# A change to a kernel

A Trainium2 kernel in raw Bass. Each change is traced through the code before it is run; then its result is given, and at the end why.

## The inputs

From the reference program:

~~~python
kernel_name = 'mk_xattn_seq_d2_seqx_r8_27a5d9'
~~~

The reference program's inputs, by name, type and shape:

~~~text
x: float32 [32, 64, 512]
ctx_4096: float32 [32, 64, 512]
mask_Bx1x4096_ff1: float32 [32, 1, 512]
L0_xattn_Wq: float32 [512, 512]
L0_xattn_Aq: float32 [512, 16]
L0_xattn_Bq: float32 [16, 512]
L0_xattn_Wk: float32 [512, 128]
L0_xattn_Ak: float32 [512, 16]
L0_xattn_Bk: float32 [16, 128]
L0_xattn_Wv: float32 [512, 128]
L0_xattn_Av: float32 [512, 16]
L0_xattn_Bv: float32 [16, 128]
L0_xattn_Wo: float32 [512, 512]
L0_xattn_Ao: float32 [512, 16]
L0_xattn_Bo: float32 [16, 512]
L1_xattn_W_in: float32 [192, 64]
L1_xattn_b_in: float32 [192]
L1_xattn_W_out: float32 [64, 64]
L1_xattn_b_out: float32 [64]
~~~

## The kernel

This version passes the check below. Parts that the changes do not touch are left out, as marked.

~~~python
from contextlib import ExitStack
import concourse.bass as bass
from concourse import mybir
F32 = mybir.dt.float32
F32R = mybir.dt.float32r
BF16 = mybir.dt.bfloat16
ACT = mybir.ActivationFunctionType
ALU = mybir.AluOpType
AX_X = mybir.AxisListType.X
N, S, H = 32, 64, 512
PAIRS = N // 2
P = 128
KT = H // P
NKV, REP, HD = 8, 4, 16
R = 16
CH, NC, NH1, HD1 = 64, 8, 8, 8
QD = 32
SCALE0 = HD ** -0.5
SCALE1 = HD1 ** -0.5
LORA = 2.0
EPS = 1e-5
PARTS = 3
MROWS = 32 * PARTS
UNITS1, UNITS0 = NC, 4
UNITS = UNITS1 + UNITS0
RING = 4
LOWS = 16
LOW = LOWS * P + 2 * P + 2 * H
CONSTS = 24 + QD + S
SROWS = 3 * QD
def low_factors(t, n):
    a = t[:, n * P:(n + 1) * P]
    right = LOWS * P
    if n < 2 * KT:
        return a, t[:, right + (n % 2) * P:right + (n % 2 + 1) * P], P
    right += 2 * P + (0 if n < 3 * KT else H)
    return a, t[:, right:right + H], H
def build(nc, xT, xn, cT, cn, mask, wq, wkv, wo, low, w1, consts, folds, fold1, ones1, b1v, w1bias, out):
    with ExitStack() as ctx:
        def sb(name, shape, dt=F32):
            return ctx.enter_context(nc.sbuf_tensor(name, shape, dt))
        def ps(name, dt=F32):
            return ctx.enter_context(nc.psum_tensor(name, [P, H], dt))
        def sem(name):
            return ctx.enter_context(nc.semaphore(name))
        masked_dram = nc.dram_tensor("masked_rows", (PAIRS, 2 * NC, 2, 2 * CH), BF16, kind="Internal").ap()
        k0_dram = nc.dram_tensor("k0_parts", (2, P, 2 * S), F32, kind="Internal").ap()
        q0_dram = nc.dram_tensor("q0_parts", (2, P, REP * 2 * S), F32, kind="Internal").ap()
        wq_sb = sb("wq_sb", [P, KT, REP, P])
        wkv_sb = sb("wkv_sb", [P, KT, 2, P])
        wo_sb = sb("wo_sb", [P, REP, H])
        woh = sb("woh", [P, REP, H], F32R)
        wol = sb("wol", [P, REP, H], F32R)
        low_sb = sb("low_sb", [P, LOW])
        w1_sb = sb("w1_sb", [P, 3, P])
        consts_sb = sb("consts_sb", [P, CONSTS])
        b1v_sb = sb("b1v_sb", [S, 1])
        w1bias_sb = sb("w1bias_sb", [S, P])
        b1_sb = consts_sb[:, 0:4]
# ... lines 60 to 66 left out
        folds_sb = sb("folds_sb", [P, 18, P], BF16)
# ... lines 68 to 72 left out
        masked_sb = sb("masked_sb", [N, 2, NC, 2, CH], BF16)
# ... lines 74 to 94 left out
        o0 = sb("o0", [P, REP, 2, S])
# ... lines 96 to 125 left out
        SN = [ps("sn0"), ps("sn1")]
        ST = [ps("st0"), ps("st1")]
        PR = [ps("pr0"), ps("pr1")]
        PV = [ps("pv0"), ps("pv1")]
        ld_first = sem("ld_first")
        ld_wkv = sem("ld_wkv")
        ld_wq = sem("ld_wq")
        ld_wo = sem("ld_wo")
        ld_mask = sem("ld_mask")
        ld_fold = sem("ld_fold")
        ld_v1b = sem("ld_v1b")
        ld_bias = sem("ld_bias")
        ld_x = sem("ld_x")
        ld_c = sem("ld_c")
# ... lines 140 to 145 left out
        ld_qk1 = sem("ld_qk1")
        st_km = sem("st_km")
        st_k0 = sem("st_k0")
        st_q0 = sem("st_q0")
        st_out = sem("st_out")
        set_mask = sem("set_mask")
        set_w = sem("set_w")
        set_bias = sem("set_bias")
        set_wo = sem("set_wo")
        set_pool = sem("set_pool")
        set_low = sem("set_low")
        pe_kv0 = sem("pe_kv0")
        pe_q0 = sem("pe_q0")
        pe_sn = sem("pe_sn")
        pe_qk1 = sem("pe_qk1")
        pe_v1 = sem("pe_v1")
        pe_mt = sem("pe_mt")
        pe_st = sem("pe_st")
        pe_pv = sem("pe_pv")
        pe_o1 = sem("pe_o1")
        pe_o0 = sem("pe_o0")
        ac_q0h = sem("ac_q0h")
        ac_k0h = sem("ac_k0h")
# ... lines 169 to 180 left out
        dv_p0 = sem("dv_p0")
        dv_qk1l = sem("dv_qk1l")
        dv_s1 = sem("dv_s1")
        dv_r1 = sem("dv_r1")
        dv_n1 = sem("dv_n1")
        dv_r0 = sem("dv_r0")
        dv_n0 = sem("dv_n0")
# ... lines 188 to 197 left out
        fold1, folds = (a.bitcast(BF16) for a in (fold1, folds))
        BANK_MM = dict(start=True, stop=True)
        block = ctx.enter_context(nc.Block())
        def after(eng, signal, count):
            if not isinstance(count, int) or count > 0:
                eng.wait_ge(signal, count)
        @block.sync
        def _(sp):
            def load_x(j):
                sp.dma_start(xT_sb[:], xT[bass.ds(j * P, P)]).then_inc(ld_x, 16)
            def load_c(j):
                sp.dma_start(cT_sb[:], cT[bass.ds(j * P, P)]).then_inc(ld_c, 16)
            def load_cn(j):
                sp.dma_start(cn_sb[:], cn[bass.ds(j * P, P), :]).then_inc(ld_cn, 16)
            def load_rows(j):
                sp.dma_start(xn_sb[:], xn[bass.ds(j * P, P), :]).then_inc(ld_xn, 16)
                for n in range(2):
                    sp.dma_start(mk_sb[n * S:(n + 1) * S, :],
                                 mask[bass.ds(j * 2 + n, 1), :].to_broadcast([S, H])).then_inc(ld_mk, 16)
            def part_out(dram, m, part, ready, j, stored):
                sp.wait_ge(ready, j + 1)
                sp.dma_start(dram[m], part).then_inc(stored, 16)
            def stack(dst, dram, order, stored, j, done):
                sp.wait_ge(stored, j * 32 + 32)
                for k, m in enumerate(order):
                    sp.dma_start(dst[k * QD:(k + 1) * QD],
                                 dram[m].rearrange("(a p) n -> p a n", a=4)).then_inc(done, 16)
            def spread_qk1(j):
                after(sp, po_m1, j * 8)
                for m, (own, other, dst) in enumerate(((q1h, q1l, qs1), (k1l, k1h, ks1))):
                    sp.wait_ge(ac_qk1h, j * 2 + m + 1)
                    sp.wait_ge(dv_qk1l, j * 2 + m + 1)
                    for n in range(2):
                        rows, moved = slice(n * S, (n + 1) * S), slice((1 - n) * S, (2 - n) * S)
                        sp.dma_start(dst[rows, n, :], own[rows, :].bitcast(F32)).then_inc(ld_qk1, 16)
                        sp.dma_start(dst[moved, n, :], other[rows, :].bitcast(F32)).then_inc(ld_qk1, 16)
            def load_masked(j):
                sp.dma_start(fold1_sb[MROWS:MROWS + PARTS].rearrange("p a c n h t -> p (a c n h t)"),
                             masked_dram[bass.ds(j, 1)].rearrange("o a n k -> o (a n k)")
                             .to_broadcast([PARTS, 4 * NC * 2 * CH])).then_inc(ld_km, 16)
            for n in range(2):
                sp.dma_start(mask_sb[n * PAIRS:(n + 1) * PAIRS],
                             mask.rearrange("(j n) h -> n j h", n=2)[n]).then_inc(ld_mask, 16)
            load_cn(0)
            sp.dma_start(w1_sb[:], w1).then_inc(ld_first, 16)
            sp.dma_start(consts_sb[:], consts).then_inc(ld_first, 16)
            for hp in range(2):
                for g in range(2):
                    sp.dma_start(fold1_sb[:, hp, g * 4:(g + 1) * 4].rearrange("p c n h t -> p (c n h t)"),
                                 fold1[:, hp]).then_inc(ld_fold, 16)
            for g in range(2):
                sp.dma_start(mT1[:, g, :], folds[:, 16, :]).then_inc(ld_fold, 16)
            sp.dma_start(w1bias_sb[:], w1bias).then_inc(ld_bias, 16)
            sp.dma_start(b1v_sb[:], b1v).then_inc(ld_bias, 16)
            sp.wait_ge(set_mask, 2)
            for n in range(2):
                sp.dma_start(masked_dram[:, :, n, :], masked_sb[n * PAIRS:(n + 1) * PAIRS]
                             .rearrange("p a c h t -> p (a c) (h t)")).then_inc(st_km, 16)
            load_c(0)
            sp.wait_ge(st_km, 16 * 2)
            sp.wait_ge(ld_fold, 16 * 7)
            load_masked(0)
            load_x(0)
            spread_qk1(0)
            sp.wait_ge(pe_v1, 1)
            load_cn(1)
            load_rows(0)
            def step(i, more, more_cn):
                if more:
                    sp.wait_ge(pe_kv0, i + 1)
                    load_c(i + 1)
                after(sp, ld_k0, i * 48)
                part_out(k0_dram, 0, k0h[:].bitcast(F32).rearrange("p b t -> p (b t)"), ac_k0h, i, st_k0)
                part_out(k0_dram, 1, k0l[:].bitcast(F32).rearrange("p b t -> p (b t)"), dv_k0l, i, st_k0)
                after(sp, po_kb0, i * 2)
                stack(ks0[:].rearrange("p a b t -> p a (b t)"), k0_dram, (0, 0, 1), st_k0, i, ld_k0)
                after(sp, ld_q0, i * 48)
                part_out(q0_dram, 0, q0h[:].bitcast(F32).rearrange("p b r q -> p (b r q)"), ac_q0h, i, st_q0)
                part_out(q0_dram, 1, q0l[:].bitcast(F32).rearrange("p b r q -> p (b r q)"), dv_q0l, i, st_q0)
                if more:
                    sp.wait_ge(pe_q0, i + 1)
                    load_x(i + 1)
                stack(qs0[:].bitcast(F32).rearrange("p a b m -> p a (b m)"), q0_dram, (0, 1, 0), st_q0, i, ld_q0)
                if more:
                    spread_qk1(i + 1)
                after(sp, dv_out, i)
                if not isinstance(i, int) or i > 0:
                    sp.dma_start(out[bass.ds((i - 1) * P, P), :], res[:]).then_inc(st_out, 16)
                    load_rows(i)
                if more:
                    sp.wait_ge(pe_st, i * UNITS + UNITS1)
                    load_masked(i + 1)
                if more_cn:
                    sp.wait_ge(pe_v1, i + 2)
                    load_cn(i + 2)
# ... lines 293 to 301 left out
        def _(pe):
            mm = nc.tensor.matmul
            def project_q1(j):
                pe.wait_ge(ld_cn, j * 16 + 16)
                mm(PR[0][:], w1_sb[:, 0], cn_sb[:], **BANK_MM).then_inc(pe_qk1, 1)
            def project_k1():
                mm(PR[1][:], w1_sb[:, 1], cn_sb[:], **BANK_MM).then_inc(pe_qk1, 1)
            def project_v1(j, a, b):
                if a == 0:
                    after(pe, ac_ex, j * UNITS - 1)
                for c in range(a, b):
                    for dup in range(2):
                        last = mm(ST[0][dup * CH:(dup + 1) * CH, c * S:(c + 1) * S],
                                  cn_sb[:, c * CH:(c + 1) * CH], w1_sb[:, 2, dup * S:(dup + 1) * S], **BANK_MM)
                if b == NC:
                    last.then_inc(pe_v1, 1)
            pe.wait_ge(ld_first, 16 * 2)
            project_q1(0)
            project_k1()
            project_v1(0, 0, NC)
            banks = SN
            pe.wait_ge(set_low, 16)
            for n in range(LOWS):
                a, b, w = low_factors(low_sb, n)
                if n >= 2:
                    pe.wait_ge(set_w, n - 1)
                mm(banks[n % 2][:, 0:w], a, b, **BANK_MM).then_inc(set_bias, 1)
            pe.wait_ge(ld_bias, 16 * 2)
            mm(PV[0][:, 0:1], w1bias_sb[:], b1v_sb[:], **BANK_MM).then_inc(set_bias, 1)
            pe.wait_ge(set_w, LOWS + 1)
            pe.wait_ge(ld_fold, 16 * 7)
            def step(i, first, more):
                def maxima1(c):
                    if c < 2:
                        after(pe, ac_w0, i * 2)
                    else:
                        pe.wait_ge(dv_mx, i * UNITS + c - 1)
                    for hp in range(2):
                        o = SN[c % 2][:, hp * 256:(hp + 1) * 256]
                        mm(o, qm1h[:, c, 2 * hp:2 * hp + 2, :].rearrange("p h q -> p (h q)"),
                           kb1h[:, c].rearrange("p a t -> p (a t)"), start=True, stop=False)
                        last = mm(o, negc_sb, fold1_sb[:, 0, c].rearrange("p n h t -> p (n h t)"),
                                  start=False, stop=True)
                    last.then_inc(pe_sn, 1)
                def maxima0(u):
                    b, rp = u // 2, u % 2
                    pe.wait_ge(dv_mx, i * UNITS + UNITS1 + u - 1)
                    mm(SN[u % 2][:], q0h[:, b, 2 * rp:2 * rp + 2, :].rearrange("p r q -> p (r q)"),
                       kb0h[:, b].rearrange("p g t -> p (g t)"), **BANK_MM).then_inc(pe_sn, 1)
                def project_q0(r):
                    for k in range(KT):
                        last = mm(PV[1][:, r * P:(r + 1) * P], wq_sb[:, k, r, :], xT_sb[:, k, :],
                                  start=(k == 0), stop=(k == KT - 1))
                    if r == REP - 1:
                        last.then_inc(pe_q0, 1)
                pe.wait_ge(ld_c, i * 16 + 16)
                after(pe, dv_n1, i * 2 - 1)
                for k in range(KT):
                    mm(PV[0][:, 0:P], wkv_sb[:, k, 0, :], cT_sb[:, k, :], start=(k == 0), stop=(k == KT - 1))
                pe.wait_ge(ac_m1, i * 16 + 8)
                pe.wait_ge(ld_km, i * 16 + 16)
                maxima1(0)
                for b in range(2):
                    for k in range(KT):
                        for dup in range(2):
                            last = mm(PV[0][dup * S:(dup + 1) * S, P + b * S:P + (b + 1) * S],
                                      cT_sb[:, k, b * S:(b + 1) * S], wkv_sb[:, k, 1, dup * S:(dup + 1) * S],
                                      start=(k == 0), stop=(k == KT - 1))
                last.then_inc(pe_kv0, 1)
                maxima1(1)
                if not first:
                    outputs1(i - 1)
                maxima1(2)
                pe.wait_ge(ld_x, i * 16 + 16)
                after(pe, dv_n1, i * 2)
                project_q0(0)
                maxima1(3)
                project_q0(1)
                pe.wait_ge(ac_m1, i * 16 + 16)
                maxima1(4)
                project_q0(2)
                maxima1(5)
                project_q0(3)
                maxima1(6)
                if more:
                    after(pe, dv_y, i)
                    project_q1(i + 1)
                maxima1(7)
                if not first:
                    outputs0(i - 1, 0)
                pe.wait_ge(po_kb0, i * 2 + 1)
                pe.wait_ge(ac_q0h, i + 1)
                maxima0(0)
                maxima0(1)
                pe.wait_ge(dv_p1, i * 5 + 5)
                mt = ST[1][:].bitcast(BF16)
                for g in range(2):
                    nc.tensor.transpose(mt[0:MROWS, g * P:(g + 1) * P], m1p[:, g].rearrange("p a m -> p (a m)"),
                                        ident_sb).then_inc(pe_mt, 1)
                if not first:
                    outputs0(i - 1, 1)
                def scores1(c):
                    if c == 0:
# ... lines 405 to 409 left out
                    for n in range(2):
                        o = ST[c % 2][:, n * 256:(n + 1) * 256]
                        kh = kb1h[:, c, 2 * n:2 * n + 2, :].rearrange("p h t -> p (h t)")
                        kx = kx1[:, c, 2 * n:2 * n + 2, :].rearrange("p h t -> p (h t)")
                        mm(o, kh, qm1h[:, c].rearrange("p h q -> p (h q)"), start=True, stop=False)
                        mm(o, kx, qx1[:, c, n].rearrange("p h q -> p (h q)"), start=False, stop=False)
                        for hp in range(2):
                            last = mm(o[:, hp * P:(hp + 1) * P],
                                      fold1_sb[:, hp, c, n].rearrange("p h t -> p (h t)"),
                                      mT1[:, c // 4, :], start=False, stop=(hp == 1))
                    last.then_inc(pe_st, 1)
                def values1(c):
                    if c == 0:
# ... lines 423 to 426 left out
                    for n in range(2):
                        for h in range(4):
                            last = mm(PV[c // 4][h * QD:(h + 1) * QD,
                                                 (n * 4 + c % 4) * CH:(n * 4 + c % 4 + 1) * CH],
                                      v1b[:, c, n, h, :],
                                      pT[:, c % RING, (n * 4 + h) * CH:(n * 4 + h + 1) * CH], **BANK_MM)
                    last.then_inc(pe_pv, 1)
                for c in range(NC):
                    scores1(c)
# ... lines 436 to 446 left out
                def scores0(u):
# ... lines 448 to 453 left out
                    for j in range(2):
# ... lines 455 to 458 left out
                        for rp in range(2):
                            last = mm(o[:, rp * P:(rp + 1) * P], fold0_sb[:, b, rp, pair, :], mT0[:],
                                      start=False, stop=(rp == 1))
                    last.then_inc(pe_st, 1)
                def values0(u):
                    pe.wait_ge(ac_ex, i * UNITS + UNITS1 + u + 1)
                    b = u // 2
                    for j in range(2):
                        pair = 2 * (u % 2) + j
                        rows = slice(pair * QD, (pair + 1) * QD)
                        pt = pT[:, u % RING, j * 256:(j + 1) * 256]
                        mm(SN[0][rows, b * 256:(b + 1) * 256], v0b[:, b, pair, :], pt, **BANK_MM)
                        last = mm(SN[1][rows, b * 256:(b + 1) * 256], ones0_sb, pt, **BANK_MM)
                    last.then_inc(pe_pv, 1)
                scores0(0)
                values1(NC - 1)
# ... lines 475 to 482 left out
            def outputs1(j):
                pe.wait_ge(dv_n1, j * 2 + 2)
                if not isinstance(j, int) or j < PAIRS - 1:
                    pe.wait_ge(ac_qk1h, j * 2 + 4)
                    pe.wait_ge(dv_qk1l, j * 2 + 4)
                for n in range(2):
                    last = mm(PR[0][n * S:(n + 1) * S, :], w1o_sb, o1n[:, n].rearrange("p g q -> p (g q)"),
                              **BANK_MM)
                last.then_inc(pe_o1, 1)
            def outputs0(j, half):
                if half == 0:
                    pe.wait_ge(ac_o0h, j + 1)
                    pe.wait_ge(po_o0l, j + 1)
                for r in (2 * half, 2 * half + 1):
                    oh = o0h[:, r].rearrange("p b q -> p (b q)")
                    ol = o0l[:, r].rearrange("p b q -> p (b q)")
                    mm(PR[1][:], oh, woh[:, r, :], start=(r == 0), stop=False)
                    mm(PR[1][:], oh, wol[:, r, :], start=False, stop=False)
                    last = mm(PR[1][:], ol, woh[:, r, :], start=False, stop=(r == REP - 1))
                if half == 1:
                    last.then_inc(pe_o0, 1)
            step(0, True, True)
            pe.wait_ge(set_wo, 2)
            with pe.Fori(1, PAIRS - 1) as i:
                step(i, False, True)
            step(PAIRS - 1, False, False)
            outputs1(PAIRS - 1)
            outputs0(PAIRS - 1, 0)
            outputs0(PAIRS - 1, 1)
        @block.scalar
        def _(act):
            f = nc.scalar.activation
            act.wait_ge(set_pool, 1)
            act.dma_start(low_sb[0:R, :], low).then_inc(set_low, 16)
            act.dma_start(wkv_sb[:], wkv).then_inc(ld_wkv, 16)
            act.dma_start(wq_sb[:], wq).then_inc(ld_wq, 16)
            act.dma_start(v1b[:], ones1).then_inc(ld_v1b, 16)
            act.dma_start(folds_sb[:], folds).then_inc(ld_fold, 16)
            act.dma_start(wo_sb[:], wo).then_inc(ld_wo, 16)
            def high_q1(j):
                after(act, ac_m1, j * 16)
                after(act, ld_qk1, j * 128)
                act.wait_ge(pe_qk1, j * 2 + 1)
                f(q1h[:], PR[0][:], ACT.Identity, bias=b1_sb[:, 0:1]).then_inc(ac_qk1h, 1)
            def high_k1(j):
                act.wait_ge(pe_qk1, j * 2 + 2)
                f(k1h[:], PR[1][:], ACT.Identity, bias=b1_sb[:, 1:2]).then_inc(ac_qk1h, 1)
            def mask_high1(j, group, a, b):
                chunks = slice(group * 4, group * 4 + 4)
                for m in range(a, b):
                    src, dst, sel = ((q1h, qm1h, selq_sb), (k1h, kb1h, selk_sb))[m // 4]
                    act.wait_ge(ac_qk1h, j * 2 + 2)
                    f(dst[:, chunks, m % 4, :],
                      src[:].bitcast(F32).rearrange("p (c q) -> p c q", c=NC)[:, chunks], ACT.Copy,
                      scale=sel[:, m % 4:m % 4 + 1]).then_inc(ac_m1, 1)
            def copy_v1(j):
                act.wait_ge(pe_v1, j + 1)
                for dup in range(2):
                    rows = slice(dup * CH, (dup + 1) * CH)
                    f(v1b[rows, :, :, :, dup * HD1:(dup + 1) * HD1].rearrange("p c n h d -> p c (n h) d"),
                      ST[0][rows].rearrange("p (c m d) -> p c m d", c=NC, d=HD1), ACT.Copy).then_inc(ac_v1, 1)
            def high_o0(j):
                act.wait_ge(dv_n0, j + 1)
                f(o0h[:].rearrange("p r b q -> p (r b q)"), o0[:].rearrange("p r b q -> p (r b q)"),
                  ACT.Copy).then_inc(ac_o0h, 1)
            act.wait_ge(ld_first, 16 * 2)
            high_q1(0)
            high_k1(0)
            mask_high1(0, 0, 0, 8)
            mask_high1(0, 1, 0, 8)
            act.wait_ge(ld_v1b, 16)
            copy_v1(0)
            def step(i, first, more):
                act.wait_ge(pe_kv0, i + 1)
                after(act, ld_k0, i * 48)
                f(k0h[:].rearrange("p b t -> p (b t)"), PV[0][:, 0:P], ACT.Copy).then_inc(ac_k0h, 1)
                if first:
                    act.wait_ge(set_pool, 2)
                for dup in range(2):
                    rows = slice(dup * S, (dup + 1) * S)
                    f(v0b[rows, :, :, dup * HD:(dup + 1) * HD],
                      PV[0][rows, P:2 * P].rearrange("p (b m d) -> p b m d", b=2, m=4),
                      ACT.Copy).then_inc(ac_v0, 1)
                if not first:
                    high_o0(i - 1)
                act.wait_ge(pe_q0, i + 1)
                after(act, ld_q0, i * 48)
                f(q0h[:].rearrange("p b r q -> p r b q"),
                  PV[1][:].rearrange("p (r b q) -> p r b q", r=REP, b=2), ACT.Copy).then_inc(ac_q0h, 1)
                if more:
                    high_q1(i + 1)
                mt = ST[1][:].bitcast(BF16)
                act.wait_ge(pe_mt, i * 3 + 2)
                for g in range(2):
                    f(mT1[0:MROWS, g, :], mt[0:MROWS, g * P:(g + 1) * P], ACT.Copy).then_inc(ac_mt, 1)
                def exps(u):
                    act.wait_ge(pe_st, i * UNITS + u + 1)
                    if u < RING:
                        after(act, pe_pv, i * UNITS)
                    else:
                        act.wait_ge(pe_pv, i * UNITS + u - RING + 1)
                    f(pT[:, u % RING, :], ST[u % 2][:], ACT.Exp,
                      scale=SCALE1 if u < UNITS1 else SCALE0).then_inc(ac_ex, 1)
                for u in range(UNITS1):
                    exps(u)
                    if more and u == 0:
                        high_k1(i + 1)
                    if more and u >= 4:
                        mask_high1(i + 1, 0, 2 * (u - 4), 2 * (u - 4) + 2)
                    if u == 4:
                        act.wait_ge(pe_mt, i * 3 + 3)
                        f(mT0[:], SN[0][:].bitcast(BF16)[0:MROWS, 0:P], ACT.Copy).then_inc(ac_mt, 1)
                for u in range(UNITS0):
                    exps(UNITS1 + u)
                    if more and u < UNITS0 - 1:
                        mask_high1(i + 1, 1, u, u + 1)
                act.wait_ge(pe_pv, i * UNITS + UNITS)
                after(act, dv_n0, i)
                f(sum0[:], SN[1][:], ACT.Copy).then_inc(ac_w0, 1)
                f(w0[:], SN[0][:], ACT.Copy).then_inc(ac_w0, 1)
                if more:
                    copy_v1(i + 1)
                if more:
                    mask_high1(i + 1, 1, 3, 8)
            step(0, True, True)
            with act.Fori(1, PAIRS - 1) as i:
                step(i, False, True)
            step(PAIRS - 1, False, False)
            high_o0(PAIRS - 1)
        @block.gpsimd
        def _(pool):
            g = nc.gpsimd
            g.memset(low_sb[:], 0.0).then_inc(set_pool, 1)
            g.memset(v0b[:], 0.0).then_inc(set_pool, 1)
            g.memset(minus_half[:], -0.5).then_inc(set_pool, 1)
            def set_out(dst, src, sel, blocks, width, done):
                shape = [src.shape[0], blocks, sel.shape[1], width]
                g.tensor_tensor(dst, src.unsqueeze(2).to_broadcast(shape),
                                sel.unsqueeze(1).unsqueeze(3).to_broadcast(shape), ALU.mult).then_inc(done, 1)
            def set_low1(j, group):
                chunks = slice(group * 4, group * 4 + 4)
                pool.wait_ge(ld_qk1, j * 128 + 128)
                for n in range(2):
                    set_out(qx1[:, chunks, n], qs1[:, n].rearrange("p (c q) -> p c q", c=NC)[:, chunks], selq_sb,
                            4, CH, po_m1)
                for n in range(2):
                    set_out(kx1[:, chunks, 2 * n:2 * n + 2],
                            ks1[:, n].rearrange("p (c t) -> p c t", c=NC)[:, chunks], selh_sb, 4, CH, po_m1)
            pool.wait_ge(ld_first, 16 * 2)
            set_low1(0, 0)
            set_low1(0, 1)
            pool.wait_ge(set_pool, 3)
            def low_o0(j):
                pool.wait_ge(ac_o0h, j + 1)
                g.tensor_tensor(o0l[:], o0[:], o0h[:].bitcast(F32), ALU.subtract).then_inc(po_o0l, 1)
            def residual(j):
                pool.wait_ge(ld_xn, j * 16 + 16)
                pool.wait_ge(dv_y, j + 1)
                g.tensor_tensor(y[:], y1[:], xn_sb[:], ALU.add).then_inc(po_y, 1)
            def deviation(j):
                pool.wait_ge(dv_st, j * 2 + 2)
                g.tensor_tensor(rstd[:], vare[:], minus_half[:], ALU.pow).then_inc(po_rstd, 1)
            def step(i, first, more):
                pool.wait_ge(ac_k0h, i + 1)
                set_out(kb0h[:], k0h[:].bitcast(F32), sel0_sb, 2, S, po_kb0)
                if not first:
                    low_o0(i - 1)
                    residual(i - 1)
                pool.wait_ge(ld_k0, i * 48 + 48)
                set_out(kx0[:].rearrange("p a b g t -> p (a b) g t"), ks0[:].rearrange("p a b t -> p (a b) t"),
                        selg_sb, 8, S, po_kb0)
                if not first:
                    deviation(i - 1)
                if more:
                    for group in range(2):
                        pool.wait_ge(pe_st, i * UNITS + 4 * group + 4)
                        set_low1(i + 1, group)
            step(0, True, True)
            with pool.Fori(1, PAIRS - 1) as i:
                step(i, False, True)
            step(PAIRS - 1, False, False)
            low_o0(PAIRS - 1)
            residual(PAIRS - 1)
            deviation(PAIRS - 1)
        @block.vector
        def _(dve):
            v = nc.vector
            dve.wait_ge(ld_mask, 16 * 2)
            for hp in range(2):
                v.tensor_scalar(masked_sb[:, hp], mask_sb[:].rearrange("p (c t) -> p c t", c=NC).unsqueeze(2)
                                .to_broadcast([N, NC, 2, CH]), 0.0, None, ALU.is_le).then_inc(set_mask, 1)
            def low_qk1(j):
                after(dve, ld_qk1, j * 128)
                for m, (hi, lo) in enumerate(((q1h, q1l), (k1h, k1l))):
                    dve.wait_ge(ac_qk1h, j * 2 + m + 1)
                    v.scalar_tensor_tensor(out=lo[:], in0=PR[m][:], scalar=b1_sb[:, m:m + 1],
                                           in1=hi[:].bitcast(F32), op0=ALU.add,
                                           op1=ALU.subtract).then_inc(dv_qk1l, 1)
            dve.wait_ge(ld_first, 16 * 2)
            low_qk1(0)
            whole = [wkv_sb[:, k, s, :] for k in range(KT) for s in range(2)]
            whole += [wq_sb[:, k].rearrange("p r m -> p (r m)") for k in range(KT)]
            whole += [wo_sb[:, r, :] for r in range(REP)]
            for n, w in enumerate(whole):
                dve.wait_ge(*((ld_wkv, 16) if n < 2 * KT else (ld_wq, 16) if n < 3 * KT else (ld_wo, 16)))
                dve.wait_ge(set_bias, n + 1)
                cols = P if n < 2 * KT else H
                v.scalar_tensor_tensor(out=w, in0=SN[n % 2][:, 0:cols], scalar=LORA, in1=w, op0=ALU.mult,
                                       op1=ALU.add).then_inc(set_w, 1)
            dve.wait_ge(set_bias, LOWS + 1)
            v.tensor_tensor(b1_sb[:, 3:4], PV[0][:, 0:1], b1_sb[:, 2:3], ALU.add).then_inc(set_w, 1)
            flat = "p r n -> p (r n)"
            dve.wait_ge(set_w, LOWS + 1)
            v.tensor_copy(woh[:].rearrange(flat), wo_sb[:].rearrange(flat)).then_inc(set_wo, 1)
            dve.wait_ge(set_wo, 1)
            v.tensor_tensor(wol[:].rearrange(flat), wo_sb[:].rearrange(flat), woh[:].bitcast(F32).rearrange(flat),
                            ALU.subtract).then_inc(set_wo, 1)
            def alone():
                dve.wait_ge(ld_mask, 16)
            def split3(m, p, r, done, at):
                v.tensor_copy(p[0], m).then_inc(done, 1)
                dve.wait_ge(done, at + 1)
                v.tensor_tensor(r[0], m, p[0], ALU.subtract).then_inc(done, 1)
                dve.wait_ge(done, at + 2)
                v.tensor_copy(p[1], r[0]).then_inc(done, 1)
                dve.wait_ge(done, at + 3)
                v.tensor_tensor(r[1], r[0], p[1], ALU.subtract).then_inc(done, 1)
                dve.wait_ge(done, at + 4)
                v.tensor_copy(p[2], r[1]).then_inc(done, 1)
            def reciprocal0(j, a, b):
                dve.wait_ge(ac_w0, j * 2 + 1)
                for k in range(a, b):
                    v.reciprocal(rec0[:, k * P:(k + 1) * P], sum0[:, k * P:(k + 1) * P]).then_inc(dv_r0, 1)
            def normalise0(j):
                dve.wait_ge(ac_w0, j * 2 + 2)
                dve.wait_ge(dv_r0, j * 4 + 4)
                v.tensor_tensor(o0[:].rearrange("p r b q -> p b r q"),
                                w0[:].rearrange("p (b r q) -> p b r q", b=2, r=REP),
                                rec0[:].rearrange("p (b r q) -> p b r q", b=2, r=REP),
                                ALU.mult).then_inc(dv_n0, 1)
            def masked_y(j):
                dve.wait_ge(pe_o1, j + 1)
                dve.wait_ge(ld_mk, j * 32 + 32)
                v.scalar_tensor_tensor(out=y1[:], in0=PR[0][:], scalar=b1_sb[:, 3:4], in1=mk_sb[:], op0=ALU.add,
                                       op1=ALU.mult).then_inc(dv_y, 1)
            def sum_z(j):
                dve.wait_ge(po_y, j + 1)
                dve.wait_ge(pe_o0, j + 1)
                v.tensor_tensor(z[:], PR[1][:], y[:], ALU.add).then_inc(dv_z, 1)
            def statistics(j):
                dve.wait_ge(dv_z, j + 1)
                v.bn_stats(stats[:], z[:]).then_inc(dv_bn, 1)
                alone()
                dve.wait_ge(dv_bn, j + 1)
                v.bn_aggr(mv[:], stats[:]).then_inc(dv_st, 1)
                dve.wait_ge(dv_st, j * 2 + 1)
                v.tensor_scalar(vare[:], mv[:, 1:2], EPS, None, ALU.add).then_inc(dv_st, 1)
            def normalise(j):
                dve.wait_ge(po_rstd, j + 1)
                after(dve, st_out, j * 16)
                v.tensor_scalar(res[:], z[:], mv[:, 0:1], rstd[:, 0:1], ALU.subtract,
                                ALU.mult).then_inc(dv_out, 1)
            def step(i, first, more):
                for u in range(UNITS1):
                    if u < 4 and not first:
                        reciprocal0(i - 1, u, u + 1)
                    dve.wait_ge(pe_sn, i * UNITS + u + 1)
                    v.tensor_reduce(m1[:, u // 4, (u % 4) * 8:(u % 4) * 8 + 8],
                                    SN[u % 2][:].rearrange("p (m t) -> p m t", t=CH), AX_X,
                                    ALU.max).then_inc(dv_mx, 1)
                    if u == 3 and not first:
                        normalise0(i - 1)
                    if u == 4 and not first:
                        masked_y(i - 1)
                    if u == 3:
                        dve.wait_ge(ac_v0, i * 2 + 2)
                        after(dve, ld_k0, i * 48)
                        v.tensor_tensor(k0l[:].rearrange("p b t -> p (b t)"), PV[0][:, 0:P],
                                        k0h[:].bitcast(F32).rearrange("p b t -> p (b t)"),
                                        ALU.subtract).then_inc(dv_k0l, 1)
                dve.wait_ge(dv_mx, i * UNITS + UNITS1)
                split3(m1[:], [m1p[:, :, k, :] for k in range(PARTS)], [m1r[:, k] for k in range(2)], dv_p1,
                       i * 5)
                for u in range(UNITS0):
                    dve.wait_ge(pe_sn, i * UNITS + UNITS1 + u + 1)
                    v.tensor_reduce(m0[:, u * NKV:(u + 1) * NKV],
                                    SN[u % 2][:].rearrange("p (m t) -> p m t", t=S), AX_X,
                                    ALU.max).then_inc(dv_mx, 1)
                    if u == 1 and not first:
                        sum_z(i - 1)
                    if u == 1:
                        dve.wait_ge(ac_q0h, i + 1)
                        after(dve, ld_q0, i * 48)
                        v.tensor_tensor(q0l[:].rearrange("p b r q -> p r b q"),
                                        PV[1][:].rearrange("p (r b q) -> p r b q", r=REP, b=2),
                                        q0h[:].bitcast(F32).rearrange("p b r q -> p r b q"),
                                        ALU.subtract).then_inc(dv_q0l, 1)
                    if u == 2 and more:
                        low_qk1(i + 1)
                dve.wait_ge(dv_mx, i * UNITS + UNITS)
                split3(m0[:], [m0p[:, k, :] for k in range(PARTS)], [m0r[:, k] for k in range(2)], dv_p0,
                       i * 5)
                if not first:
                    statistics(i - 1)
                if not first:
                    normalise(i - 1)
                for k in range(2):
                    alone()
                    dve.wait_ge(pe_pv, i * UNITS + 4 * k + 4)
                    v.stream_shuffle(sum1[:], PV[k][:], [j % 16 + 16 for j in range(32)]).then_inc(dv_s1, 1)
                    dve.wait_ge(dv_s1, i * 2 + k + 1)
                    v.reciprocal(rec1[:], sum1[:]).then_inc(dv_r1, 1)
                    dve.wait_ge(dv_r1, i * 2 + k + 1)
                    v.tensor_tensor(o1n[:, :, k, :], PV[k][:].rearrange("p (n q) -> p n q", n=2),
                                    rec1[:].rearrange("p (n q) -> p n q", n=2), ALU.mult).then_inc(dv_n1, 1)
            step(0, True, True)
            with dve.Fori(1, PAIRS - 1) as i:
# ... lines 800 to 807 left out
def lay_out(inp):
    import numpy as np
    def bf16(a):
        return (np.asarray(a, np.float32).view(np.uint32) >> 16).astype(np.uint16)
    x, c = np.asarray(inp["x"]), np.asarray(inp["ctx_4096"])
    def turned(a):
        return np.ascontiguousarray(a.reshape(PAIRS, P, KT, P).transpose(0, 3, 2, 1)).reshape(PAIRS * P, KT, P)
    def by_r(a, axis):
        s = a.shape
        a = a.reshape(s[:axis] + (NKV, REP, HD) + s[axis + 1:])
        return np.swapaxes(a, axis, axis + 1).reshape(s)
    def by_half(a):
        return a.reshape(-1, 4, 2, HD).transpose(0, 2, 1, 3).reshape(-1, P)
# ... lines 821 to 832 left out
    C = 64
    w1 = []
# ... lines 835 to 848 left out
    biases = [np.tile(b, 2).reshape(P, 1) for b in (bin_[0:C], bin_[C:2 * C], bout, np.zeros(C, np.float32))]
# ... lines 850 to 862 left out
    folds = np.zeros((P, 18, P), np.float32)
# ... lines 864 to 886 left out
def kernel(**inputs):
    import concourse.bacc as _bacc
    from concourse.bass_utils import run_bass_kernel_spmd as _run
    nc = _bacc.Bacc("TRN2", target_bir_lowering=False, num_devices=1)
    arrays = lay_out(inputs)
    args = {k: nc.dram_tensor(f"in_{k}", a.shape, mybir.dt.from_np(a.dtype), kind="ExternalInput").ap()
            for k, a in arrays.items()}
    out = nc.dram_tensor("out", (N * S, H), F32, kind="ExternalOutput").ap()
    build(nc, out=out, **args)
    r = _run(nc, [{f"in_{k}": a for k, a in arrays.items()}], core_ids=[0])
    return r.results[0]["out"].reshape(N, S, H)
~~~

## The check

Each version is built for the chip and then run in the instruction-level simulator with its race detector on. The run must end, and the outputs must be finite and agree with the reference within bounds. A version can fail by a data race, a semaphore race, a deadlock, NaN or inf, wrong values, a read of memory that it has not written, or a refusal by the build. The simulator fills memory that was never written with NaN and refuses most reads of bytes that still belong to an earlier tile.

## Change 1, to the kernel above

~~~diff
--- before.py
+++ after.py
@@ -153,6 +153,7 @@
         set_bias = sem("set_bias")
         set_wo = sem("set_wo")
         set_pool = sem("set_pool")
+        set_clear = sem("set_clear")
         set_low = sem("set_low")
         pe_kv0 = sem("pe_kv0")
         pe_q0 = sem("pe_q0")
@@ -235,30 +236,30 @@
                 sp.dma_start(fold1_sb[MROWS:MROWS + PARTS].rearrange("p a c n h t -> p (a c n h t)"),
                              masked_dram[bass.ds(j, 1)].rearrange("o a n k -> o (a n k)")
                              .to_broadcast([PARTS, 4 * NC * 2 * CH])).then_inc(ld_km, 16)
+            load_cn(0)
+            sp.dma_start(w1_sb[:], w1).then_inc(ld_first, 16)
+            sp.dma_start(consts_sb[:], consts).then_inc(ld_first, 16)
             for n in range(2):
                 sp.dma_start(mask_sb[n * PAIRS:(n + 1) * PAIRS],
                              mask.rearrange("(j n) h -> n j h", n=2)[n]).then_inc(ld_mask, 16)
-            load_cn(0)
-            sp.dma_start(w1_sb[:], w1).then_inc(ld_first, 16)
-            sp.dma_start(consts_sb[:], consts).then_inc(ld_first, 16)
+            sp.dma_start(w1bias_sb[:], w1bias).then_inc(ld_bias, 16)
+            sp.dma_start(b1v_sb[:], b1v).then_inc(ld_bias, 16)
+            load_c(0)
+            sp.wait_ge(set_mask, 2)
+            for n in range(2):
+                sp.dma_start(masked_dram[:, :, n, :], masked_sb[n * PAIRS:(n + 1) * PAIRS]
+                             .rearrange("p a c h t -> p (a c) (h t)")).then_inc(st_km, 16)
+            spread_qk1(0)
             for hp in range(2):
                 for g in range(2):
                     sp.dma_start(fold1_sb[:, hp, g * 4:(g + 1) * 4].rearrange("p c n h t -> p (c n h t)"),
                                  fold1[:, hp]).then_inc(ld_fold, 16)
             for g in range(2):
                 sp.dma_start(mT1[:, g, :], folds[:, 16, :]).then_inc(ld_fold, 16)
-            sp.dma_start(w1bias_sb[:], w1bias).then_inc(ld_bias, 16)
-            sp.dma_start(b1v_sb[:], b1v).then_inc(ld_bias, 16)
-            sp.wait_ge(set_mask, 2)
-            for n in range(2):
-                sp.dma_start(masked_dram[:, :, n, :], masked_sb[n * PAIRS:(n + 1) * PAIRS]
-                             .rearrange("p a c h t -> p (a c) (h t)")).then_inc(st_km, 16)
-            load_c(0)
             sp.wait_ge(st_km, 16 * 2)
             sp.wait_ge(ld_fold, 16 * 7)
             load_masked(0)
             load_x(0)
-            spread_qk1(0)
             sp.wait_ge(pe_v1, 1)
             load_cn(1)
             load_rows(0)
@@ -319,16 +320,18 @@
             project_q1(0)
             project_k1()
             project_v1(0, 0, NC)
-            banks = SN
+            def low_product(n, bank):
+                a, b, w = low_factors(low_sb, n)
+                mm(bank[:, 0:w], a, b, **BANK_MM).then_inc(set_bias, 1)
             pe.wait_ge(set_low, 16)
-            for n in range(LOWS):
-                a, b, w = low_factors(low_sb, n)
+            for n in range(3 * KT):
                 if n >= 2:
                     pe.wait_ge(set_w, n - 1)
-                mm(banks[n % 2][:, 0:w], a, b, **BANK_MM).then_inc(set_bias, 1)
+                low_product(n, SN[n % 2])
+            pe.wait_ge(set_w, 3 * KT - 1)
             pe.wait_ge(ld_bias, 16 * 2)
-            mm(PV[0][:, 0:1], w1bias_sb[:], b1v_sb[:], **BANK_MM).then_inc(set_bias, 1)
-            pe.wait_ge(set_w, LOWS + 1)
+            mm(SN[0][:, 0:1], w1bias_sb[:], b1v_sb[:], **BANK_MM).then_inc(set_bias, 1)
+            pe.wait_ge(set_w, 2 * KT)
             pe.wait_ge(ld_fold, 16 * 7)
             def step(i, first, more):
                 def maxima1(c):
@@ -358,6 +361,8 @@
                 after(pe, dv_n1, i * 2 - 1)
                 for k in range(KT):
                     mm(PV[0][:, 0:P], wkv_sb[:, k, 0, :], cT_sb[:, k, :], start=(k == 0), stop=(k == KT - 1))
+                if first:
+                    pe.wait_ge(set_w, 3 * KT + 1)
                 pe.wait_ge(ac_m1, i * 16 + 8)
                 pe.wait_ge(ld_km, i * 16 + 16)
                 maxima1(0)
@@ -371,6 +376,10 @@
                 maxima1(1)
                 if not first:
                     outputs1(i - 1)
+                else:
+                    pe.wait_ge(dv_qk1l, 2)
+                    for n in range(2):
+                        low_product(3 * KT + n, PR[n])
                 maxima1(2)
                 pe.wait_ge(ld_x, i * 16 + 16)
                 after(pe, dv_n1, i * 2)
@@ -379,10 +388,16 @@
                 project_q0(1)
                 pe.wait_ge(ac_m1, i * 16 + 16)
                 maxima1(4)
+                if first:
+                    for n in range(2, 4):
+                        pe.wait_ge(set_w, 3 * KT + n)
+                        low_product(3 * KT + n, PR[n % 2])
                 project_q0(2)
                 maxima1(5)
                 project_q0(3)
                 maxima1(6)
+                if first:
+                    pe.wait_ge(set_w, LOWS + 1)
                 if more:
                     after(pe, dv_y, i)
                     project_q1(i + 1)
@@ -507,18 +522,20 @@
                 step(i, False, True)
             step(PAIRS - 1, False, False)
             outputs1(PAIRS - 1)
-            outputs0(PAIRS - 1, 0)
-            outputs0(PAIRS - 1, 1)
+            pe.wait_ge(dv_n0, PAIRS)
+            for k in range(REP):
+                last = mm(PR[1][:], o0[:, k].rearrange("p b q -> p (b q)"), wo_sb[:, k, :], start=(k == 0),
+                          stop=(k == REP - 1))
+            last.then_inc(pe_o0, 1)
         @block.scalar
         def _(act):
             f = nc.scalar.activation
             act.wait_ge(set_pool, 1)
+            act.wait_ge(set_clear, 1)
             act.dma_start(low_sb[0:R, :], low).then_inc(set_low, 16)
             act.dma_start(wkv_sb[:], wkv).then_inc(ld_wkv, 16)
             act.dma_start(wq_sb[:], wq).then_inc(ld_wq, 16)
             act.dma_start(v1b[:], ones1).then_inc(ld_v1b, 16)
-            act.dma_start(folds_sb[:], folds).then_inc(ld_fold, 16)
-            act.dma_start(wo_sb[:], wo).then_inc(ld_wo, 16)
             def high_q1(j):
                 after(act, ac_m1, j * 16)
                 after(act, ld_qk1, j * 128)
@@ -552,6 +569,8 @@
             mask_high1(0, 1, 0, 8)
             act.wait_ge(ld_v1b, 16)
             copy_v1(0)
+            act.dma_start(folds_sb[:], folds).then_inc(ld_fold, 16)
+            act.dma_start(wo_sb[:], wo).then_inc(ld_wo, 16)
             def step(i, first, more):
                 act.wait_ge(pe_kv0, i + 1)
                 after(act, ld_k0, i * 48)
@@ -608,11 +627,10 @@
             with act.Fori(1, PAIRS - 1) as i:
                 step(i, False, True)
             step(PAIRS - 1, False, False)
-            high_o0(PAIRS - 1)
         @block.gpsimd
         def _(pool):
             g = nc.gpsimd
-            g.memset(low_sb[:], 0.0).then_inc(set_pool, 1)
+            g.memset(low_sb[:, 0:LOW // 2], 0.0).then_inc(set_pool, 1)
             g.memset(v0b[:], 0.0).then_inc(set_pool, 1)
             g.memset(minus_half[:], -0.5).then_inc(set_pool, 1)
             def set_out(dst, src, sel, blocks, width, done):
@@ -661,12 +679,12 @@
             with pool.Fori(1, PAIRS - 1) as i:
                 step(i, False, True)
             step(PAIRS - 1, False, False)
-            low_o0(PAIRS - 1)
             residual(PAIRS - 1)
             deviation(PAIRS - 1)
         @block.vector
         def _(dve):
             v = nc.vector
+            v.memset(low_sb[:, LOW // 2:], 0.0).then_inc(set_clear, 1)
             dve.wait_ge(ld_mask, 16 * 2)
             for hp in range(2):
                 v.tensor_scalar(masked_sb[:, hp], mask_sb[:].rearrange("p (c t) -> p c t", c=NC).unsqueeze(2)
@@ -680,23 +698,26 @@
                                            op1=ALU.subtract).then_inc(dv_qk1l, 1)
             dve.wait_ge(ld_first, 16 * 2)
             low_qk1(0)
-            whole = [wkv_sb[:, k, s, :] for k in range(KT) for s in range(2)]
-            whole += [wq_sb[:, k].rearrange("p r m -> p (r m)") for k in range(KT)]
-            whole += [wo_sb[:, r, :] for r in range(REP)]
-            for n, w in enumerate(whole):
-                dve.wait_ge(*((ld_wkv, 16) if n < 2 * KT else (ld_wq, 16) if n < 3 * KT else (ld_wo, 16)))
-                dve.wait_ge(set_bias, n + 1)
-                cols = P if n < 2 * KT else H
-                v.scalar_tensor_tensor(out=w, in0=SN[n % 2][:, 0:cols], scalar=LORA, in1=w, op0=ALU.mult,
+            def whole(w, n, bank, loaded):
+                dve.wait_ge(loaded, 16)
+                dve.wait_ge(set_bias, n + 1 if n < 3 * KT else n + 2)
+                v.scalar_tensor_tensor(out=w, in0=bank[:, 0:w.shape[1]], scalar=LORA, in1=w, op0=ALU.mult,
                                        op1=ALU.add).then_inc(set_w, 1)
-            dve.wait_ge(set_bias, LOWS + 1)
-            v.tensor_tensor(b1_sb[:, 3:4], PV[0][:, 0:1], b1_sb[:, 2:3], ALU.add).then_inc(set_w, 1)
-            flat = "p r n -> p (r n)"
-            dve.wait_ge(set_w, LOWS + 1)
-            v.tensor_copy(woh[:].rearrange(flat), wo_sb[:].rearrange(flat)).then_inc(set_wo, 1)
-            dve.wait_ge(set_wo, 1)
-            v.tensor_tensor(wol[:].rearrange(flat), wo_sb[:].rearrange(flat), woh[:].bitcast(F32).rearrange(flat),
-                            ALU.subtract).then_inc(set_wo, 1)
+            for n in range(2 * KT):
+                whole(wkv_sb[:, n // 2, n % 2, :], n, SN[n % 2], ld_wkv)
+            for n in range(2 * KT, 3 * KT):
+                whole(wq_sb[:, n - 2 * KT].rearrange("p r m -> p (r m)"), n, SN[n % 2], ld_wq)
+            dve.wait_ge(set_bias, 3 * KT + 1)
+            v.tensor_tensor(b1_sb[:, 3:4], SN[0][:, 0:1], b1_sb[:, 2:3], ALU.add).then_inc(set_w, 1)
+            def whole_out(r):
+                whole(wo_sb[:, r, :], 3 * KT + r, PR[r % 2], ld_wo)
+            def split_out():
+                flat = "p r n -> p (r n)"
+                dve.wait_ge(set_w, LOWS + 1)
+                v.tensor_copy(woh[:].rearrange(flat), wo_sb[:].rearrange(flat)).then_inc(set_wo, 1)
+                dve.wait_ge(set_wo, 1)
+                v.tensor_tensor(wol[:].rearrange(flat), wo_sb[:].rearrange(flat),
+                                woh[:].bitcast(F32).rearrange(flat), ALU.subtract).then_inc(set_wo, 1)
             def alone():
                 dve.wait_ge(ld_mask, 16)
             def split3(m, p, r, done, at):
@@ -750,6 +771,8 @@
                     v.tensor_reduce(m1[:, u // 4, (u % 4) * 8:(u % 4) * 8 + 8],
                                     SN[u % 2][:].rearrange("p (m t) -> p m t", t=CH), AX_X,
                                     ALU.max).then_inc(dv_mx, 1)
+                    if u in (1, 2, 4, 5) and first:
+                        whole_out((0, 1, 1, 2, 2, 3)[u])
                     if u == 3 and not first:
                         normalise0(i - 1)
                     if u == 4 and not first:
@@ -782,9 +805,10 @@
                 dve.wait_ge(dv_mx, i * UNITS + UNITS)
                 split3(m0[:], [m0p[:, k, :] for k in range(PARTS)], [m0r[:, k] for k in range(2)], dv_p0,
                        i * 5)
-                if not first:
+                if first:
+                    split_out()
+                else:
                     statistics(i - 1)
-                if not first:
                     normalise(i - 1)
                 for k in range(2):
                     alone()
~~~

### Trace

1. Hunks in order.
- `set_clear` is a new semaphore.
- SP prologue: reorders the mask, w1, consts, bias and `load_c(0)` loads, and moves `spread_qk1(0)` ahead of the fold loads.
- PE prologue: only `3 * KT` = 12 low products remain, on SN. The bias product moves from PV[0] to SN[0].
- PE step: `set_w` waits are added. Low products 12 to 15 go to PR[0]/PR[1] inside step 0.
- PE tail: the last pair uses `o0` and `wo_sb` directly.
- ACT: waits on `set_clear`, issues the folds and wo loads after `copy_v1(0)`, and drops the last `high_o0`.
- Pool: the memset is halved, and the last `low_o0` is dropped.
- DVE: memsets the other half of `low_sb`. `whole` becomes a function, with `whole_out` and `split_out` inside step 0.

2. Is `low_sb` fully written before PE reads it? LOW = 2048+256+1024 = 3328, so Pool clears 0:1664 and DVE 1664:3328. ACT waits `set_pool` 1 and `set_clear` 1, then starts the DMA. PE waits `set_low` 16, which follows both. Closed.

3. Can the SP order deadlock? SP waits `set_mask` 2, which needs only `ld_mask`, already issued. `spread_qk1(0)` waits `ac_qk1h` 1, 2 and `dv_qk1l` 1, 2. ACT and DVE reach those after `ld_first` and `pe_qk1`, and PE needs `ld_cn`, also already issued. ACT's loads of `low_sb`, `wkv_sb`, `wq_sb` and `v1b` come earlier in its program, after the two memsets. The fold loads come later on SP, and nothing before them waits on `ld_fold`. ACT's folds load now follows `copy_v1(0)`, which needs `pe_v1` 1. PE gives that before its `ld_fold` wait. The total is 4+2+1 = 7 DMAs, or 112 = 16*7. Closed.

4. Is `masked_dram` still stored before it is loaded? `sp.wait_ge(st_km, 16 * 2)` still stands before `load_masked(0)`, and the fold writes are awaited too, so rows 96 to 98 are written afterwards. Closed.

5. PE prologue by hand. Products n=0,1 go out freely. n=2 waits `set_w` 1, and n=11 waits 10. The bias product into SN[0] waits 11, so `whole` for n=10 has read SN[0]. This gives `set_bias` 13. DVE waits 13, reads SN[0][:,0:1] and raises `set_w` to 13. `maxima1(0)` follows `set_w` 13, so both SN banks have been read. PV[0] starts after `set_w` 11, which covers all eight wkv corrections. `b1_sb[:, 3:4]` is a column the early readers do not use. Closed.

6. Are PR[0] and PR[1] free at low products 12 and 13? PE waits `dv_qk1l` 2. Each DVE subtraction first waits for ACT's `ac_qk1h`, so both readers are done. `set_bias` becomes 14, then 15. DVE needs `pe_sn` 2 to reach u=1, and PE gives that before these products. No cycle.

7. Which rows does DVE correct? The line is `if u in (1, 2, 4, 5) and first: whole_out((0, 1, 1, 2, 2, 3)[u])`. The tuple by index is 0:0, 1:1, 2:1, 3:2, 4:2, 5:3. Hence u=1 gives r=1, u=2 gives r=1 again, u=4 gives r=2, and u=5 gives r=3. Row 0 is never corrected, and row 1 is corrected twice.

8. Do the counts notice? At u=1, r=1: n=13, wait `set_bias` 15, read PR[1], write `wo_sb[:, 1, :]`, `set_w` 14. At u=2, r=1: wait `set_bias` 15 (already met), read PR[1] and `wo_sb[:, 1, :]`, write it again, `set_w` 15. PE's product 14 waits `set_w` 14 and overwrites PR[0], whose product 12 nobody read. Product 15 waits `set_w` 15 and overwrites PR[1] after both reads. At u=4, `set_bias` 16 is met and PR[0] is read. At u=5, 17 is met and PR[1] is read. `set_w` ends at 12+1+4 = 17 = LOWS + 1. Nothing hangs.

9. Is the second access to `wo_sb[:, 1, :]` ordered behind the first? Both are DVE instructions, with the second reading as `in1` what the first writes. Between them stand the wait `pe_sn` 3 and one reduce. `pe_sn` 3 comes from `maxima1(2)`, which waits `dv_mx` 1, the reduce at u=0, before the first correction. `set_bias` 15 also precedes it. `ld_wo` is old. No wait on `set_w` 14 reaches DVE by any path.

10. Does program order on DVE suffice? The Trainium skill's VectorE page says the drain does not make a same-engine read-after-write safe. It also says that one intervening DVE op removed the stale read in measurement, so silicon would probably read good data here. That is an observation about timing and supplies no completion edge. The kernel guards its dependent same-engine reads with self waits: `dve.wait_ge(set_wo, 1)`, `dve.wait_ge(dv_r0, j * 4 + 4)` even across an intervening reduce, and ACT's `ac_qk1h` wait before `mask_high1`. The repeated correction has no such wait, so it is an unordered write and read, and an unordered write pair, on one row.

11. What if the detector accepts program order? Then `wo_sb` row 0 lacks its LoRA product and row 1 has it doubled. `split_out` copies that into `woh` and `wol`, and every pair's output uses it. Values would be finite and wrong.

12. Remaining places. `split_out` waits `set_w` 17, and PE waits `set_wo` 2 before the second step. `project_q1(1)` waits `set_w` 17, so PR[0] has been read. The tail waits `dv_n0` 16, which follows `sum_z(14)` on DVE, so PR[1] is free. `o0` and `wo_sb` are both F32. The removed `high_o0` and `low_o0` fed only the removed `outputs0` calls. The end of DVE's block and part of PE's step are left out and are not judged.

13. Weighing: the tuple index repeats row 1 on every schedule. The first thing met is the second `whole_out(1)`, which touches bytes of the first with no semaphore between them, during step 0. Wrong output values come only later. A data race is the forecast, with wrong values as the runner-up if same-engine order is accepted.

Verdict before the run: it fails with a data race (chance of passing: 3 in 100).

### Result

The version failed with a data race.

~~~text
RaceCondition: Single-core race (core 0)
READ(wo_sb) without proper synchronization with prior op WRITE(wo_sb) which is DVE instruction #21, but this READ is only synchronized with DVE instructions through #19.
Prior Instruction I-1936 : DVE TensorScalarPtr wait:S[set_bias]>=15 out=[dt.float32@wo_sb_set+512:[[2048, 128], [1, 512]]] in=[dt.float32@pr1_set:[[512, 128], [1, 512]], 2, dt.float32@wo_sb_set+512:[[2048, 128], [1, 512]]] op0=AluOpType.mult reverse0=False op1=AluOpType.add reverse1=False apply_transpose=False is_tensor_scalar_addr=False is_scalar_tensor_tensor=True is_tensor_tensor_scan=False negate_second_output=False  update:S[set_w]++1
Current Instruction I-1941 : DVE TensorScalarPtr wait:S[set_bias]>=15 out=[dt.float32@wo_sb_set+512:[[2048, 128], [1, 512]]] in=[dt.float32@pr1_set:[[512, 128], [1, 512]], 2, dt.float32@wo_sb_set+512:[[2048, 128], [1, 512]]] op0=AluOpType.mult reverse0=False op1=AluOpType.add reverse1=False apply_transpose=False is_tensor_scalar_addr=False is_scalar_tensor_tensor=True is_tensor_tensor_scan=False negate_second_output=False  update:S[set_w]++1
~~~

## Trying a fix

Step 7 found the fault, with step 9's missing wait: the tuple gives row 1 at u=1 and u=2. I-1936 and I-1941 are those two calls, both at `wo_sb_set+512` with `set_bias` 15; DVE instruction #21 lies beyond #19. The tuple must yield rows 0, 1, 2, 3.

~~~diff
--- before.py
+++ after.py
@@ -773,5 +773,5 @@
                                     ALU.max).then_inc(dv_mx, 1)
                     if u in (1, 2, 4, 5) and first:
-                        whole_out((0, 1, 1, 2, 2, 3)[u])
+                        whole_out((0, 0, 1, 1, 2, 3)[u])
                     if u == 3 and not first:
                         normalise0(i - 1)
~~~

Indices 1, 2, 4 and 5 now give rows 0, 1, 2 and 3, so each row is corrected once and no two corrections share bytes. The `set_bias` waits become 14 to 17, and `set_w` still ends at 17. Products 14 and 15 wait for 14 and 15, after the reads of PR[0] and PR[1]. No cycle appears. The remaining risk is a second fault in the left-out tail or in the moved loads, which seems small. Chance of passing: 91 in 100.

The patched version passed the check.

The patched version passed: with each row corrected once, the race is gone and the output agrees with the reference; it was not run on a chip. The wrong values of step 11 were never run by themselves. The patch cures the fault: it changes the row chosen, adds no wait, and gives up no overlap or part of the change.

## Why change 1 failed

On DVE, a read of what an earlier instruction on the same engine wrote needs a wait or an explicit drain that covers the write; the checker does not take program order for one. Before the change, `for n, w in enumerate(whole)` took each row once, so no correction read or wrote a row that another correction wrote, and none needed such a wait.

A chip would be harmed by the indexing whatever the timing: row 0 of `wo_sb` lacks its product, and row 1 has it doubled where the second correction reads what the first wrote (values not run). The race alone is less certain there: the Trainium skill's VectorE page says that the drain does not make a same-engine read-after-write safe, but one intervening DVE op removed the stale read in measurement, and a reduce lies between.

The trace in hindsight. The forecast was right. Steps 7 and 9 decided it and hold. Steps 11 and 13 left open whether the checker accepts DVE program order with a reduce between; the result settles that it does not. Step 11's wrong values remain not run, since the race stops the check first. The patched version bears out the counts of step 8: `set_w` still ends at 12 + 1 + 4 = 17, so the counts could not tell the wrong rows from the right ones. Step 12 marks the left-out parts as not judged.

To carry over. When a loop is replaced by calls at chosen iterations through a lookup, evaluate the lookup at each iteration used and check that every row comes up exactly once; semaphore counts can still add up when one row is repeated and another missed.
